# A change to a kernel

A Trainium2 kernel in raw Bass. Each change is traced through the code before it is run; then its result is given, and at the end why.

## The inputs

From the reference program:

~~~python
kernel_name = 'mk_xattn_ffn_d1_seqx_r8_f188b9'
~~~

The reference program's inputs, by name, type and shape:

~~~text
x: float32 [8, 128, 256]
ctx_2048: float32 [8, 128, 256]
L0_xattn_time_decay: float32 [256]
L0_xattn_time_first: float32 [256]
L0_ffn_norm_w: float32 [256]
L0_ffn_gate_w: float32 [32, 256]
L0_ffn_w13: float32 [32, 256, 256]
L0_ffn_w2: float32 [32, 128, 256]
L0_ffn_shared_gate_w: float32 [256, 128]
L0_ffn_shared_up_w: float32 [256, 128]
L0_ffn_shared_down_w: float32 [128, 256]
~~~

## The kernel

This version passes the check below. Parts that the changes do not touch are left out, as marked.

~~~python
import concourse.bass as bass
from concourse import mybir
from contextlib import ExitStack
F32 = mybir.dt.float32
BF16 = mybir.dt.bfloat16
I32 = mybir.dt.int32
U32 = mybir.dt.uint32
ALU = mybir.AluOpType
ACT = mybir.ActivationFunctionType
AX = mybir.AxisListType
P = 128
B, T, C = 8, 128, 256
E, K, F = 32, 4, 128
CAP = 2 * B * T * K // E
HC = C // P
ROWS_E = B * T
LN_EPS, RMS_EPS = 1e-5, 1e-6
EXP_LN = 6
PICKS = B * T * K
RW = C + 2 * K
OUTSIDE = 16384
U_MAX = 60.0
POOL_SUMS = (1, 3, 6)
FIRST = 2
W2L = 4
W13L = 8
EARLY = 8
XB = 6
AHEAD = 2
BITS = 16
SHARED_AFTER = 5
YB = 8
def xattn_moe(nc, x, ctx_in, time_decay, time_first, norm_w, gate_w, w13, w2, sh_gate, sh_up, sh_down, out):
    ctx = ExitStack()
    with ctx:
        def sb(name, shape, dt=F32):
            return ctx.enter_context(nc.sbuf_tensor(name, shape, dt))
        def sem(name):
            return ctx.enter_context(nc.semaphore(name))
        rows_in = nc.dram_tensor("rows_in", (E * ROWS_E, RW), F32, kind="Internal").ap()
        rows_out = nc.dram_tensor("rows_out", (PICKS, C), F32, kind="Internal").ap()
        last_rows = nc.dram_tensor("last_rows", (E, C), F32, kind="Internal").ap()
        x_all = sb("x_all", [P, B, C])
        v_all = sb("v_all", [P, B, C])
        base_all = sb("base_all", [P, B, C])
        gu_all = sb("gu_all", [P, 2, B, T])
        w_all = sb("w_all", [P, B, K])
        slot_all = sb("slot_all", [P, B, K], I32)
        tags = sb("tags", [P, B, 2 * K])
        beyond = sb("beyond", [P, B, K])
        fits = sb("fits", [P, B, K])
        last_all = sb("last_all", [P, B * K], I32)
        late_all = sb("late_all", [P, B * K], I32)
        halves = sb("halves", [P, E])
        bit = sb("bit", [P, E])
        big = sb("big", [P, E // BITS], I32)
        slot_max = sb("slot_max", [P, 1])
# ... lines 58 to 62 left out
        iota_e = sb("iota_e", [P, E])
# ... lines 64 to 87 left out
        S = sb("S", [P, 2, 2, HC, T])
        ND = sb("ND", [P, 2, 2, HC, T])
        ln_den = sb("ln_den", [P, 2, HC, T])
        R0 = sb("R0", [P, 2, HC, T])
        DR = sb("DR", [P, 2, HC, T])
        R = sb("R", [P, 2, HC, T])
        Y = sb("Y", [P, 2, HC, T])
# ... lines 95 to 104 left out
        n_row = sb("n_row", [P, B, RW])
        hT = sb("hT", [P, 2, HC, T])
        top8 = sb("top8", [P, 2, 8])
        idx8 = sb("idx8", [P, 2, 8], U32)
        nmax = sb("nmax", [P, 2, 1])
        ew = sb("ew", [P, B, K])
        esum = sb("esum", [P, B])
        rsum = sb("rsum", [P, B])
        onehot = sb("onehot", [P, 2, K, E])
        mask = sb("mask", [P, B, E], BF16)
        slots = sb("slots", [P, 2, E])
        picked = sb("picked", [P, 2, K, E])
        last_idx = sb("last_idx", [P, 2], I32)
        late_row = sb("late_row", [P, C])
        w13_all = sb("w13_all", [P, E, HC, 2, F])
        w2_all = sb("w2_all", [P, E, C])
        xg = [sb(f"xg{q}", [P, 2, RW]) for q in range(XB)]
        own = sb("own", [P, E, 2, K])
        owned = sb("owned", [P, E, 2])
        pick_idx = sb("pick_idx", [P, E, 2], I32)
        xT = sb("xT", [P, 2, HC, CAP])
        zeros = xT[:, :, :, :].rearrange("p j h s -> p (j h s)")[:, 0:2 * RW]
        sg = sb("sg", [P, 2, CAP])
        act_t = sb("act_t", [P, 2, CAP])
        sg_all = sb("sg_all", [P, B, T])
        yo = [w13_all[:, e].rearrange("p h a f -> p (h a f)").rearrange("p (a c) -> p a c", a=2) for e in range(E)]
        G = w2_all[:, :, :].rearrange("p (b k) c -> p b k c", b=B)
        res = v_all
        part = x_all[:, 0:2 * (K - 1), :].rearrange("p (n k) c -> p n k c", n=2)
        pool_part = n_row[:, :, :].rearrange("p b c -> p (b c)")[:, 0:(K - 1) * C].rearrange("p (k c) -> p k c", k=K - 1)
        bank = [ctx.enter_context(nc.psum_tensor(f"bank{i}", [P, 512], F32)) for i in range(8)]
        XT = [bank[j][:, :].rearrange("p (a h t) -> p a h t", a=2, h=HC) for j in range(2)]
        YT = [bank[2 + j][:, 0:C] for j in range(2)]
        NT = [bank[4 + j][:, 0:C].rearrange("p (h t) -> p h t", h=HC) for j in range(2)]
        LG = bank[6][:, 0:E]
        PO = bank[6][:, 64:64 + E]
        TOT = bank[6][:, 128:128 + E]
        SGU = bank[7][:, 0:2 * T].rearrange("p (a t) -> p a t", a=2)
        GWT = bank[7][:, 320:320 + HC * E].rearrange("p (h e) -> p h e", h=HC)
        COLT = bank[7][:, 256:256 + 3 * HC]
        FX = [bank[j][:, :].rearrange("p (h s) -> p h s", h=HC) for j in range(2)]
        FG = [bank[2 + j][:, :].rearrange("p (a s) -> p a s", a=2) for j in range(2)]
        FY = [bank[4 + j][:, :].rearrange("p (a c) -> p a c", a=2) for j in range(2)]
        names = """colT_ready cols6_done x0_in x1_in v0_in v1_in col_in gw_in sh_in sdn_in zero_set consts ident_set tri_set
            st1_done mv1_done low_done ve1_done rstd1_done nb1_done decay_e tf_clamped cols_done decay_done gwT_ready gwT_done
            ek_ready ekv_ready xt_ready col0_done scan_done nd_done ln_ready r0_ready dr_done recip_done y_ready yt_ready x1_ready st2_done
            mv2_done ve2_done rs2_done nm2_done one_rs2_done nb2_done n_ready base_ready nt_ready hT_ready lg_ready
            top_ready idx_done expert_ready nmax_done ew_ready rsum_done w_done tagged onehot_done mask_ready
            pos_ready slots_done picked_done slot_ready own_done owned_done pick_ready fits_done last_all_done last_set slot_max_done slot_top_done overflow_done fixed pickno_ready
            gu_ready gu_done sh_s sh_a tot_ready big_done bit_set halves_done beyond_done sh_y sh_b f_xt f_x f_g f_s f_a f_y f_yo tail_part res_ready weighted pool_part_done pool_res_ready""".split()
        s = {n: sem(n) for n in names}
        scattered = [sem(f"scattered{b}") for b in range(B)]
        w13_in = [sem(f"w13_in{g}") for g in range(W13L)]
        w2_in = [sem(f"w2_in{g}") for g in range(W2L)]
        xg_in = [sem(f"xg_in{q}") for q in range(XB)]
        row_out = [sem(f"row_out{q}") for q in range(YB)]
        gathered = [sem(f"gathered{b}") for b in range(B + 1)]
        last_stored = sem("last_stored")
        zeroed = [sem(f"zeroed{a}") for a in range(2)]
        last_in = sem("last_in")
        late_out = sem("late_out")
        out_done = sem("out_done")
        pool_out_done = sem("pool_out_done")
        def run(stages):
            for n in range(min(lag for lag, _ in stages), B + max(lag for lag, _ in stages)):
                for lag, stage in stages:
                    if 0 <= n - lag < B:
                        stage(n - lag, (n - lag) % 2)
        block = ctx.enter_context(nc.Block())
        @block.sync
        def _(sp):
# ... lines 176 to 186 left out
            def load_w13(g):
                sp.dma_start(w13_all[:, g * n:(g + 1) * n].rearrange("p e h a f -> p (e h) (a f)"),
                             w13[g * n:(g + 1) * n].rearrange("e (h p) f -> p (e h) f", p=P)).then_inc(w13_in[g], 16)
            def load_w2(g):
                sp.dma_start(w2_all[:, g * m:(g + 1) * m, :], w2[g * m:(g + 1) * m].rearrange("e p c -> p e c"))\
                    .then_inc(w2_in[g], 16)
# ... lines 193 to 200 left out
                load_w13(g)
                if g % 2 == 0:
                    load_w2(g // 2)
            def load_rows(e):
                sp.dma_start(xg[e % XB][:, :, :],
                             rows_in[e * ROWS_E:e * ROWS_E + CAP, :].rearrange("(a p) c -> p a c", p=P))\
                    .then_inc(xg_in[e % XB], 16)
            for b in range(B):
                sp.wait_ge(scattered[b], 16 * K)
            for e in range(XB):
                load_rows(e)
            for e in range(E):
                if e + XB < E:
                    sp.wait_ge(s["f_xt"], e + 1)
                    sp.wait_ge(s["own_done"], e + 1)
                    load_rows(e + XB)
                if e % 2 == 0 and EARLY + e // 2 < W13L:
                    load_w13(EARLY + e // 2)
                    if (EARLY + e // 2) % 2 == 0:
                        load_w2((EARLY + e // 2) // 2)
            sp.wait_ge(s["f_yo"], E)
            sp.dma_start(last_rows.rearrange("(o e) c -> o e c", o=1),
                         w13_all[P - 1:P, :, 1].rearrange("p e a f -> p e (a f)")).then_inc(last_stored, 16)
            ov = out.rearrange("b t c -> t b c")
            for q in range(YB):
                sp.wait_ge(row_out[q], 32 * E // YB)
            sp.wait_ge(s["fixed"], 1)
            picks = rows_out.rearrange("(b p k) c -> b p k c", b=B, k=K)
            for b in range(B):
                for n, ks in enumerate((slice(0, K),) if b < B - 1 else (slice(0, K // 2), slice(K // 2, K))):
                    sp.dma_start(G[:, b, ks], picks[b, :, ks, :]).then_inc(gathered[b + n], 16)
            mine = [b for b in range(B) if b not in POOL_SUMS]
            for n, b in enumerate(mine):
                sp.wait_ge(s["res_ready"], n + 1)
                sp.dma_start(ov[:, b:b + 1, :], res[:, b:b + 1, :]).then_inc(out_done, 16)
            sp.wait_ge(out_done, 16 * len(mine))
            sp.wait_ge(last_stored, 16)
        @block.gpsimd
        def _(pool):
# ... lines 240 to 249 left out
                      allow_small_or_imprecise_dtypes=True).then_inc(s["consts"], 1)
            pool.iota(slot0[:, :], [[ROWS_E, E]], base=0, channel_multiplier=0,
                      allow_small_or_imprecise_dtypes=True).then_inc(s["consts"], 1)
            pool.iota(tags[:, :, K:2 * K], [[T * K, B], [1, K]], base=-OUTSIDE, channel_multiplier=K,
                      allow_small_or_imprecise_dtypes=True).then_inc(s["pickno_ready"], 1)
            pool.wait_ge(s["ident_set"], 1)
            pool.affine_select(out=ident[:, :], in_=ident[:, :], compare_op=ALU.not_equal, fill=1.0, base=0,
# ... lines 257 to 264 left out
                pool.tensor_scalar(odd, odd, float(1 << (1 << i)), None, ALU.mult).then_inc(s["bit_set"], 1)
# ... lines 266 to 271 left out
            def norm_scales(b, j):
                pool.wait_ge(s["ve2_done"], b + 1)
                pool.tensor_tensor(rs2[:, j, :], ve2[:, j, :], neg_half[:, 0:2], ALU.pow).then_inc(s["rs2_done"], 1)
            def scatter(b, j):
                pool.wait_ge(zeroed[0], 16 * E // 2)
                if b:
                    pool.wait_ge(zeroed[1], 16 * E // 2)
                pool.wait_ge(s["n_ready"], b + 1)
                pool.wait_ge(s["tagged"], b + 1)
                pool.wait_ge(s["slot_ready"], b + 1)
                for k in range(K):
                    pool.indirect_dma_start(rows_in, bass.IndirectOffsetOnAxis(ap=slot_all[:, b, k:k + 1], axis=0),
                                            n_row[:, b, :], None)\
                        .then_inc(scattered[b], 16)
            run([(2, norm_scales), (4, scatter)])
            pool.wait_ge(s["slot_max_done"], 1)
            pool.partition_all_reduce(slot_top[:, :], slot_max[:, :], P, bass.bass_isa.ReduceOp.max).then_inc(s["slot_top_done"], 1)
            def scatter_out(e, q):
                pool.wait_ge(s["f_yo"], e + 1)
                for a in range(2):
                    pool.indirect_dma_start(rows_out, bass.IndirectOffsetOnAxis(ap=pick_idx[:, e, a:a + 1], axis=0),
                                            yo[e][:, a, :], None, bounds_check=PICKS - 1, oob_is_err=False)\
                        .then_inc(row_out[q], 16)
            pool.wait_ge(s["overflow_done"], 1)
            pool.wait_ge(s["last_all_done"], 2)
            flag = pool.value_load(overflow[0:1, 0:1], min_val=0, max_val=1)
            for e in range(E):
                scatter_out(e, e % YB)
            with pool.If(flag != 0):
                pool.wait_ge(last_stored, 16)
                for m in range(B * K):
                    pool.tensor_copy(last_idx[:, 0:1], last_all[:, m:m + 1]).then_inc(s["last_set"], 1)
                    pool.tensor_copy(last_idx[:, 1:2], late_all[:, m:m + 1]).then_inc(s["last_set"], 1)
                    pool.wait_ge(s["last_set"], 2 * m + 2)
                    pool.indirect_dma_start(late_row[:, :], None, last_rows,
                                            bass.IndirectOffsetOnAxis(ap=last_idx[:, 0:1], axis=0),
                                            bounds_check=E - 1, oob_is_err=False).then_inc(last_in, 16)
                    pool.wait_ge(last_in, 16 * (m + 1))
                    pool.indirect_dma_start(rows_out, bass.IndirectOffsetOnAxis(ap=last_idx[:, 1:2], axis=0),
                                            late_row[:, :], None, bounds_check=PICKS - 1, oob_is_err=False)\
                        .then_inc(late_out, 16)
                    pool.wait_ge(late_out, 16 * (m + 1))
            pool.sem_inc(s["fixed"], 1)
            for n, b in enumerate(POOL_SUMS):
                for k in range(K):
                    src = base_all[:, b, :] if k == 0 else pool_part[:, k - 1, :]
                    dst = res[:, b, :] if k == K - 1 else pool_part[:, k, :]
                    pool.wait_ge(s["weighted"], K * n + k + 1)
                    if k:
                        pool.wait_ge(s["pool_part_done"], (K - 1) * n + k)
                    pool.tensor_tensor(dst, G[:, b, k, :], src, ALU.add)\
                        .then_inc(s["pool_res_ready" if k == K - 1 else "pool_part_done"], 1)
        @block.scalar
        def _(act):
            for m, vec in enumerate((time_decay, time_first, norm_w)):
# ... lines 327 to 343 left out
            def exp_k(b, j):
                act.wait_ge(s["nb1_done"], 1 if b < FIRST else 2)
                if b >= 2:
                    act.wait_ge(s["xt_ready"], b - 1)
                act.activation(ek[:, j, :], x_all[:, bass.ds(b, 1), :].rearrange("p o c -> p (o c)"), ACT.Exp,
                               bias=nb1[:, bass.ds(b, 1)], scale=rstd1[:, bass.ds(b, 1)]).then_inc(s["ek_ready"], 1)
# ... lines 350 to 371 left out
            def normed(b, j):
                act.wait_ge(s["nb2_done"], b + 1)
                act.activation(n_row[:, b, 0:C], x1[:, j, :], ACT.Identity, bias=nb2[:, j, 1:2],
                               scale=rs2[:, j, 1:2]).then_inc(s["n_ready"], 1)
            def base(b, j):
                act.wait_ge(s["one_rs2_done"], b + 1)
                act.activation(base_all[:, bass.ds(b, 1), :].rearrange("p o c -> p (o c)"), x1[:, j, :], ACT.Identity,
                               bias=nb2[:, j, 0:1], scale=one_rs2[:, j, :]).then_inc(s["base_ready"], 1)
            def normed_T(b, j):
                act.wait_ge(s["nt_ready"], b + 1)
                if b >= 2:
                    act.wait_ge(s["gu_ready"], b - 1)
                for h in range(HC):
                    act.activation(hT[:, j, h, :], NT[j][:, h, :], ACT.Copy, scale=nw[:, h:h + 1]).then_inc(s["hT_ready"], 1)
            def negative_max(b, j):
                act.wait_ge(s["top_ready"], b + 1)
                if b >= 2:
                    act.wait_ge(s["ew_ready"], b - 1)
                act.activation(nmax[:, j, :], top8[:, j, 0:1], ACT.Copy, scale=-1.0).then_inc(s["nmax_done"], 1)
            def pick_weights(b, j):
                act.wait_ge(s["nmax_done"], b + 1)
                act.activation(ew[:, b, :], top8[:, j, 0:K], ACT.Exp, bias=nmax[:, j, :],
                               accum_out=esum[:, b:b + 1]).then_inc(s["ew_ready"], 1)
            def tag_rows(b, j):
                act.wait_ge(s["expert_ready"], b + 1)
                act.activation(n_row[:, b, C:RW], tags[:, b, :], ACT.Copy).then_inc(s["tagged"], 1)
            def shared_to_sbuf(b, j):
                act.wait_ge(s["gu_ready"], b + 1)
                act.activation(gu_all[:, :, b, :], SGU, ACT.Copy).then_inc(s["gu_done"], 1)
            run([(-2, exp_k), (3, negative_max), (2, shifts), (2, normed), (3, pick_weights), (0, first_reciprocal),
                 (2, normed_T), (3, shared_to_sbuf), (3, tag_rows), (2, base)])
            act.wait_ge(s["gu_done"], B)
            act.activation(sg_all[:, :, :], gu_all[:, 0], ACT.Silu).then_inc(s["sh_s"], 1)
            def rows_to_sbuf(e, j):
                act.wait_ge(s["f_xt"], e + 1)
                for h in range(HC):
                    last = act.activation(xT[:, j, h, :], FX[j][:, h, :], ACT.Copy, scale=nw[:, h:h + 1])
                last.then_inc(s["f_x"], 1)
            def silu(e, j):
                act.wait_ge(s["f_g"], e + 1)
                act.activation(sg[:, j, :], FG[j][:, 0, :], ACT.Silu).then_inc(s["f_s"], 1)
            rows_to_sbuf(0, 0)
            for e in range(E):
                if e < E - 1:
                    rows_to_sbuf(e + 1, (e + 1) % 2)
                silu(e, e % 2)
            act.wait_ge(s["sh_b"], B // 2)
            act.wait_ge(s["w_done"], 1)
            for b in POOL_SUMS:
                act.wait_ge(gathered[b], 16)
                for k in range(K):
                    act.activation(G[:, b, k, :], G[:, b, k, :], ACT.Copy, scale=w_all[:, b, k:k + 1])\
                        .then_inc(s["weighted"], 1)
            ov = out.rearrange("b t c -> t b c")
            for n, b in enumerate(POOL_SUMS):
                act.wait_ge(s["pool_res_ready"], n + 1)
                act.dma_start(ov[:, b:b + 1, :], res[:, b:b + 1, :]).then_inc(pool_out_done, 16)
            act.wait_ge(pool_out_done, 16 * len(POOL_SUMS))
        @block.vector
        def _(dve):
            def first_shift(n, lo, hi):
                dve.wait_ge(s["mv1_done"], hi)
                dve.wait_ge(s["rstd1_done"], n + 1)
                dve.scalar_tensor_tensor(out=nb1[:, lo:hi], in0=mv1[:, lo:hi, 0], scalar=-1.0, in1=rstd1[:, lo:hi],
                                         op0=ALU.mult, op1=ALU.mult).then_inc(s["nb1_done"], 1)
# ... lines 437 to 457 left out
            def others_stats(b, j):
                if b == 0:
                    dve.wait_ge(s["x1_in"], 16)
                    first_stats(FIRST, B)
            def others_shift(b, j):
                if b == 0:
                    first_shift(1, FIRST, B)
            def times_v(b, j):
                if b in (0, FIRST):
                    dve.wait_ge(s["v1_in" if b else "v0_in"], 16)
                dve.wait_ge(s["ek_ready"], b + 1)
                dve.tensor_tensor(ekv[:, j, :], ek[:, j, :], v_all[:, b, :], ALU.mult).then_inc(s["ekv_ready"], 1)
# ... lines 470 to 500 left out
            def quotient(b, j):
                dve.wait_ge(s["recip_done"], b + 1)
                if b >= 2:
                    dve.wait_ge(s["yt_ready"], b - 1)
                dve.tensor_tensor(Y[:, j], ND[:, j, 1], R[:, j], ALU.mult).then_inc(s["y_ready"], 1)
            def residual(b, j):
                dve.wait_ge(s["yt_ready"], b + 1)
                if b >= 2:
                    dve.wait_ge(s["base_ready"], b - 1)
                dve.tensor_tensor(x1[:, j, :], YT[j], x_all[:, b, :], ALU.add).then_inc(s["x1_ready"], 1)
            def stats(b, j):
                dve.wait_ge(s["x1_ready"], b + 1)
                dve.bn_stats(st2[:, j, :], x1[:, j, :]).then_inc(s["st2_done"], 1)
# ... lines 514 to 531 left out
            def top_experts(b, j):
                dve.wait_ge(s["top_ready"], b + 1)
                dve.max_index(idx8[:, j, :], top8[:, j, :], LG).then_inc(s["idx_done"], 1)
            def expert_tags(b, j):
                dve.wait_ge(s["idx_done"], b + 1)
                dve.tensor_scalar(tags[:, b, 0:K], idx8[:, j, 0:K], 1.0, None, ALU.add).then_inc(s["expert_ready"], 1)
            def one_hot(b, j):
                dve.wait_ge(s["expert_ready"], b + 1)
                dve.tensor_tensor(onehot[:, j, :, :], iota_e[:, :].unsqueeze(1).to_broadcast([P, K, E]),
                                  tags[:, b, 0:K].unsqueeze(2).to_broadcast([P, K, E]), ALU.is_equal)\
                    .then_inc(s["onehot_done"], 1)
            def picks_mask(b, j):
                dve.wait_ge(s["onehot_done"], b + 1)
                with nc.allow_low_precision("zeros and ones"):
                    dve.tensor_reduce(mask[:, b, :], onehot[:, j, :, :].rearrange("p k e -> p e k"), AX.X, ALU.add)\
                        .then_inc(s["mask_ready"], 1)
            def next_slots(b, j):
                dve.wait_ge(s["pos_ready"], b + 1)
                dve.tensor_tensor(slots[:, j, :], PO, slot0[:, :], ALU.add).then_inc(s["slots_done"], 1)
            def picked_slots(b, j):
                dve.wait_ge(s["slots_done"], b + 1)
                dve.tensor_tensor(picked[:, j], onehot[:, j, :, :], slots[:, j, :].unsqueeze(1).to_broadcast([P, K, E]),
                                  ALU.mult).then_inc(s["picked_done"], 1)
            def slot_numbers(b, j):
                dve.wait_ge(s["picked_done"], b + 1)
                with nc.allow_low_precision("row numbers are whole numbers below 2^15"):
                    dve.tensor_reduce(slot_all[:, b, :], picked[:, j], AX.X, ALU.add).then_inc(s["slot_ready"], 1)
            run([(0, scan), (3, top_logits), (0, num_den), (3, top_experts), (1, newton_product), (3, expert_tags),
                 (1, newton_step), (3, one_hot), (1, quotient), (3, picks_mask), (-1, times_v), (-1, others_stats), (0, others_shift), (1, residual),
                 (3, next_slots), (1, stats), (3, picked_slots), (1, mean_var), (3, slot_numbers), (1, variances)])
            dve.wait_ge(s["sh_s"], 1)
            dve.tensor_tensor(sg_all[:, :, :], sg_all[:, :, :], gu_all[:, 1], ALU.mult).then_inc(s["sh_a"], 1)
            dve.wait_ge(s["tot_ready"], 1)
# ... lines 565 to 573 left out
                dve.wait_ge(s["base_ready"], 2 * c + 2)
                dve.tensor_tensor(base_all[:, 2 * c:2 * c + 2, :], base_all[:, 2 * c:2 * c + 2, :], FY[c % 2],
                                  ALU.add).then_inc(s["sh_b"], 1)
            dve.wait_ge(s["ew_ready"], B)
            dve.reciprocal(rsum[:, :], esum[:, :]).then_inc(s["rsum_done"], 1)
            dve.wait_ge(s["rsum_done"], 1)
            dve.tensor_tensor(w_all[:, :, :], ew[:, :, :], rsum[:, :].unsqueeze(2).to_broadcast([P, B, K]), ALU.mult)\
                .then_inc(s["w_done"], 1)
            dve.wait_ge(s["slot_ready"], B)
            dve.wait_ge(s["expert_ready"], B)
            dve.wait_ge(s["pickno_ready"], 1)
            dve.scalar_tensor_tensor(out=beyond[:, :, :], in0=tags[:, :, 0:K], scalar=float(-ROWS_E),
                                     in1=slot_all[:, :, :], op0=ALU.mult, op1=ALU.add).then_inc(s["beyond_done"], 1)
            dve.wait_ge(s["beyond_done"], 1)
            dve.tensor_reduce(slot_max[:, :], beyond[:, :, :].rearrange("p b k -> p (b k)"), AX.X, ALU.max)\
                .then_inc(s["slot_max_done"], 1)
            dve.tensor_scalar(fits[:, :, :], beyond[:, :, :], float(CAP - ROWS_E), float(OUTSIDE), ALU.is_lt, ALU.mult)\
                .then_inc(s["fits_done"], 1)
            dve.wait_ge(s["fits_done"], 1)
            dve.scalar_tensor_tensor(out=last_all[:, :].rearrange("p (b k) -> p b k", b=B), in0=fits[:, :, :], scalar=-1.0,
                                     in1=tags[:, :, 0:K], op0=ALU.add, op1=ALU.add).then_inc(s["last_all_done"], 1)
            dve.scalar_tensor_tensor(out=late_all[:, :].rearrange("p (b k) -> p b k", b=B), in0=fits[:, :, :],
                                     scalar=float(OUTSIDE), in1=tags[:, :, K:2 * K], op0=ALU.add, op1=ALU.add)\
                .then_inc(s["last_all_done"], 1)
            dve.wait_ge(s["slot_top_done"], 1)
            dve.tensor_scalar(overflow[:, :], slot_top[:, :], float(CAP - ROWS_E), None, ALU.is_ge)\
                .then_inc(s["overflow_done"], 1)
            def picks_of_slots(e):
                rows = xg[e % XB]
                dve.wait_ge(xg_in[e % XB], 16 * (e // XB + 1))
                dve.scalar_tensor_tensor(out=own[:, e], in0=rows[:, :, C:C + K], scalar=iota_e[:, e:e + 1],
                                         in1=rows[:, :, C + K:RW], op0=ALU.is_equal, op1=ALU.mult)\
                    .then_inc(s["own_done"], 1)
                dve.wait_ge(s["own_done"], e + 1)
                dve.tensor_reduce(owned[:, e], own[:, e], AX.X, ALU.add).then_inc(s["owned_done"], 1)
                dve.wait_ge(s["owned_done"], e + 1)
                dve.tensor_scalar(pick_idx[:, e, :], owned[:, e], float(OUTSIDE), None, ALU.add)\
                    .then_inc(s["pick_ready"], 1)
            def gated(e, j):
                dve.wait_ge(s["f_s"], e + 1)
                dve.tensor_tensor(act_t[:, j, :], sg[:, j, :], FG[j][:, 1, :], ALU.mult).then_inc(s["f_a"], 1)
            def rows_out_to_sbuf(e):
                dve.wait_ge(s["f_y"], e + 1)
                dve.tensor_copy(yo[e], FY[e % 2]).then_inc(s["f_yo"], 1)
            for e in range(AHEAD):
                picks_of_slots(e)
            for e in range(E):
# ... lines 621 to 623 left out
                if e + AHEAD < E:
                    picks_of_slots(e + AHEAD)
            rows_out_to_sbuf(E - 1)
            dve.wait_ge(s["sh_b"], B // 2)
            dve.wait_ge(s["w_done"], 1)
            mine = [b for b in range(B) if b not in POOL_SUMS]
            for n, b in enumerate(mine):
                dve.wait_ge(gathered[b], 16)
                for k in range(K):
                    src = base_all[:, b, :] if k == 0 else part[:, n % 2, k - 1, :]
                    dst = res[:, b, :] if k == K - 1 else part[:, n % 2, k, :]
                    if k:
                        dve.wait_ge(s["tail_part"], (K - 1) * n + k)
                    if b == B - 1 and k == K // 2:
                        dve.wait_ge(gathered[B], 16)
                    dve.scalar_tensor_tensor(out=dst, in0=G[:, b, k, :], scalar=w_all[:, b, k:k + 1], in1=src,
                                             op0=ALU.mult, op1=ALU.add)\
                        .then_inc(s["res_ready" if k == K - 1 else "tail_part"], 1)
        @block.tensor
        def _(pe):
            pe.wait_ge(s["ident_set"], 2)
# ... lines 645 to 743 left out
            def down_half(e, j, a):
                return nc.tensor.matmul(FY[j][:, a, :], act_t[:, j, a * P:(a + 1) * P], w2_all[:, e, :],
                                        start=True, stop=True)
# ... lines 747 to 754 left out
            def second(e):
                return flags[e // BITS] & (1 << e % BITS)
# ... lines 757 to 764 left out
_INS = ['x', 'ctx_2048', 'L0_xattn_time_decay', 'L0_xattn_time_first', 'L0_ffn_norm_w', 'L0_ffn_gate_w',
        'L0_ffn_w13', 'L0_ffn_w2', 'L0_ffn_shared_gate_w', 'L0_ffn_shared_up_w', 'L0_ffn_shared_down_w']
def kernel(**inputs):
# ... lines 768 to 773 left out
    for name in _INS:
        a = _np.ascontiguousarray(inputs[name])
        arrays[f"in_{name}_dram"] = a
        args.append(nc.dram_tensor(f"in_{name}_dram", a.shape, _mybir.dt.from_np(a.dtype), kind="ExternalInput").ap())
    args.append(nc.dram_tensor("out_dram", (B, T, C), _mybir.dt.float32, kind="ExternalOutput").ap())
# ... lines 779 to 782 left out
~~~

## The check

Each version is built for the chip and then run in the instruction-level simulator with its race detector on. The run must end, and the outputs must be finite and agree with the reference within bounds. A version can fail by a data race, a semaphore race, a deadlock, NaN or inf, wrong values, a read of memory that it has not written, or a refusal by the build. The simulator fills memory that was never written with NaN and refuses most reads of bytes that still belong to an earlier tile.

## Change 1, to the kernel above

~~~diff
--- before.py
+++ after.py
@@ -16,11 +16,13 @@
 ROWS_E = B * T
 LN_EPS, RMS_EPS = 1e-5, 1e-6
 EXP_LN = 6
-PICKS = B * T * K
-RW = C + 2 * K
+RW = C + 2 * K + 2
+TAG, EXPW, NORM, ROW = C, C + K, C + 2 * K, C + 2 * K + 1
+ACCS = 2
+SPARE = 2 * P
+ACC = SPARE + B * T
 OUTSIDE = 16384
 U_MAX = 60.0
-POOL_SUMS = (1, 3, 6)
 FIRST = 2
 W2L = 4
 W13L = 8
@@ -38,19 +40,19 @@
         def sem(name):
             return ctx.enter_context(nc.semaphore(name))
         rows_in = nc.dram_tensor("rows_in", (E * ROWS_E, RW), F32, kind="Internal").ap()
-        rows_out = nc.dram_tensor("rows_out", (PICKS, C), F32, kind="Internal").ap()
+        sums = nc.dram_tensor("sums", (ACCS * ACC, C), F32, kind="Internal").ap()
         last_rows = nc.dram_tensor("last_rows", (E, C), F32, kind="Internal").ap()
         x_all = sb("x_all", [P, B, C])
         v_all = sb("v_all", [P, B, C])
         base_all = sb("base_all", [P, B, C])
         gu_all = sb("gu_all", [P, 2, B, T])
-        w_all = sb("w_all", [P, B, K])
         slot_all = sb("slot_all", [P, B, K], I32)
-        tags = sb("tags", [P, B, 2 * K])
         beyond = sb("beyond", [P, B, K])
         fits = sb("fits", [P, B, K])
         last_all = sb("last_all", [P, B * K], I32)
         late_all = sb("late_all", [P, B * K], I32)
+        late_rows = sb("late_rows", [P, B, K])
+        spare = sb("spare", [P, ACCS, 2])
         halves = sb("halves", [P, E])
         bit = sb("bit", [P, E])
         big = sb("big", [P, E // BITS], I32)
@@ -107,15 +109,14 @@
         top8 = sb("top8", [P, 2, 8])
         idx8 = sb("idx8", [P, 2, 8], U32)
         nmax = sb("nmax", [P, 2, 1])
-        ew = sb("ew", [P, B, K])
         esum = sb("esum", [P, B])
-        rsum = sb("rsum", [P, B])
         onehot = sb("onehot", [P, 2, K, E])
         mask = sb("mask", [P, B, E], BF16)
         slots = sb("slots", [P, 2, E])
         picked = sb("picked", [P, 2, K, E])
         last_idx = sb("last_idx", [P, 2], I32)
         late_row = sb("late_row", [P, C])
+        late_sum = sb("late_sum", [P, C])
         w13_all = sb("w13_all", [P, E, HC, 2, F])
         w2_all = sb("w2_all", [P, E, C])
         xg = [sb(f"xg{q}", [P, 2, RW]) for q in range(XB)]
@@ -124,14 +125,13 @@
         pick_idx = sb("pick_idx", [P, E, 2], I32)
         xT = sb("xT", [P, 2, HC, CAP])
         zeros = xT[:, :, :, :].rearrange("p j h s -> p (j h s)")[:, 0:2 * RW]
+        zero_rows = zeros[:, 0:2 * C]
         sg = sb("sg", [P, 2, CAP])
         act_t = sb("act_t", [P, 2, CAP])
         sg_all = sb("sg_all", [P, B, T])
         yo = [w13_all[:, e].rearrange("p h a f -> p (h a f)").rearrange("p (a c) -> p a c", a=2) for e in range(E)]
-        G = w2_all[:, :, :].rearrange("p (b k) c -> p b k c", b=B)
-        res = v_all
-        part = x_all[:, 0:2 * (K - 1), :].rearrange("p (n k) c -> p n k c", n=2)
-        pool_part = n_row[:, :, :].rearrange("p b c -> p (b c)")[:, 0:(K - 1) * C].rearrange("p (k c) -> p k c", k=K - 1)
+        raw = [w2_all[:, e, :] for e in range(E)]
+        G = (x_all, v_all)
         bank = [ctx.enter_context(nc.psum_tensor(f"bank{i}", [P, 512], F32)) for i in range(8)]
         XT = [bank[j][:, :].rearrange("p (a h t) -> p a h t", a=2, h=HC) for j in range(2)]
         YT = [bank[2 + j][:, 0:C] for j in range(2)]
@@ -149,22 +149,23 @@
             st1_done mv1_done low_done ve1_done rstd1_done nb1_done decay_e tf_clamped cols_done decay_done gwT_ready gwT_done
             ek_ready ekv_ready xt_ready col0_done scan_done nd_done ln_ready r0_ready dr_done recip_done y_ready yt_ready x1_ready st2_done
             mv2_done ve2_done rs2_done nm2_done one_rs2_done nb2_done n_ready base_ready nt_ready hT_ready lg_ready
-            top_ready idx_done expert_ready nmax_done ew_ready rsum_done w_done tagged onehot_done mask_ready
+            top_ready idx_done expert_ready nmax_done ew_ready norm_done onehot_done mask_ready
             pos_ready slots_done picked_done slot_ready own_done owned_done pick_ready fits_done last_all_done last_set slot_max_done slot_top_done overflow_done fixed pickno_ready
-            gu_ready gu_done sh_s sh_a tot_ready big_done bit_set halves_done beyond_done sh_y sh_b f_xt f_x f_g f_s f_a f_y f_yo tail_part res_ready weighted pool_part_done pool_res_ready""".split()
+            gu_ready gu_done sh_s sh_a tot_ready big_done bit_set halves_done beyond_done sh_y sh_b f_xt f_x f_g f_s f_a f_y f_yo f_raw res_ready late_weighted""".split()
         s = {n: sem(n) for n in names}
         scattered = [sem(f"scattered{b}") for b in range(B)]
         w13_in = [sem(f"w13_in{g}") for g in range(W13L)]
         w2_in = [sem(f"w2_in{g}") for g in range(W2L)]
         xg_in = [sem(f"xg_in{q}") for q in range(XB)]
         row_out = [sem(f"row_out{q}") for q in range(YB)]
-        gathered = [sem(f"gathered{b}") for b in range(B + 1)]
+        sum_in = [sem(f"sum_in{c}") for c in range(B // 2)]
+        sums_zeroed = sem("sums_zeroed")
+        base_stored = sem("base_stored")
         last_stored = sem("last_stored")
         zeroed = [sem(f"zeroed{a}") for a in range(2)]
         last_in = sem("last_in")
         late_out = sem("late_out")
         out_done = sem("out_done")
-        pool_out_done = sem("pool_out_done")
         def run(stages):
             for n in range(min(lag for lag, _ in stages), B + max(lag for lag, _ in stages)):
                 for lag, stage in stages:
@@ -201,6 +202,9 @@
                 load_w13(g)
                 if g % 2 == 0:
                     load_w2(g // 2)
+            sp.dma_start(sums[0:SPARE].rearrange("(p a) c -> p (a c)", a=2), zero_rows).then_inc(sums_zeroed, 16)
+            sp.dma_start(sums[ACC:2 * ACC].rearrange("(p n a) c -> p n (a c)", p=P, a=2),
+                         zero_rows.unsqueeze(1).to_broadcast([P, ACC // (2 * P), 2 * C])).then_inc(sums_zeroed, 16)
             def load_rows(e):
                 sp.dma_start(xg[e % XB][:, :, :],
                              rows_in[e * ROWS_E:e * ROWS_E + CAP, :].rearrange("(a p) c -> p a c", p=P))\
@@ -209,31 +213,32 @@
                 sp.wait_ge(scattered[b], 16 * K)
             for e in range(XB):
                 load_rows(e)
+            sp.wait_ge(s["sh_b"], B // 2)
+            sp.dma_start(sums[SPARE:ACC].rearrange("(b p) c -> p b c", p=P), base_all[:, :, :]).then_inc(base_stored, 16)
             for e in range(E):
                 if e + XB < E:
                     sp.wait_ge(s["f_xt"], e + 1)
-                    sp.wait_ge(s["own_done"], e + 1)
+                    sp.wait_ge(s["f_yo"], e + 1)
                     load_rows(e + XB)
                 if e % 2 == 0 and EARLY + e // 2 < W13L:
                     load_w13(EARLY + e // 2)
                     if (EARLY + e // 2) % 2 == 0:
                         load_w2((EARLY + e // 2) // 2)
-            sp.wait_ge(s["f_yo"], E)
-            sp.dma_start(last_rows.rearrange("(o e) c -> o e c", o=1),
-                         w13_all[P - 1:P, :, 1].rearrange("p e a f -> p e (a f)")).then_inc(last_stored, 16)
+            sp.wait_ge(s["f_raw"], E)
+            sp.dma_start(last_rows.rearrange("(o e) c -> o e c", o=1), w2_all[P - 1:P, :, :]).then_inc(last_stored, 16)
             ov = out.rearrange("b t c -> t b c")
             for q in range(YB):
                 sp.wait_ge(row_out[q], 32 * E // YB)
             sp.wait_ge(s["fixed"], 1)
-            picks = rows_out.rearrange("(b p k) c -> b p k c", b=B, k=K)
-            for b in range(B):
-                for n, ks in enumerate((slice(0, K),) if b < B - 1 else (slice(0, K // 2), slice(K // 2, K))):
-                    sp.dma_start(G[:, b, ks], picks[b, :, ks, :]).then_inc(gathered[b + n], 16)
-            mine = [b for b in range(B) if b not in POOL_SUMS]
-            for n, b in enumerate(mine):
-                sp.wait_ge(s["res_ready"], n + 1)
-                sp.dma_start(ov[:, b:b + 1, :], res[:, b:b + 1, :]).then_inc(out_done, 16)
-            sp.wait_ge(out_done, 16 * len(mine))
+            for c in range(B // 2):
+                for a in range(ACCS):
+                    lo = a * ACC + SPARE + 2 * c * T
+                    sp.dma_start(G[a][:, 2 * c:2 * c + 2, :], sums[lo:lo + 2 * T].rearrange("(b p) c -> p b c", p=P))\
+                        .then_inc(sum_in[c], 16)
+            for c in range(B // 2):
+                sp.wait_ge(s["res_ready"], c + 1)
+                sp.dma_start(ov[:, 2 * c:2 * c + 2, :], G[0][:, 2 * c:2 * c + 2, :]).then_inc(out_done, 16)
+            sp.wait_ge(out_done, 16 * B // 2)
             sp.wait_ge(last_stored, 16)
         @block.gpsimd
         def _(pool):
@@ -250,7 +255,9 @@
                       allow_small_or_imprecise_dtypes=True).then_inc(s["consts"], 1)
             pool.iota(slot0[:, :], [[ROWS_E, E]], base=0, channel_multiplier=0,
                       allow_small_or_imprecise_dtypes=True).then_inc(s["consts"], 1)
-            pool.iota(tags[:, :, K:2 * K], [[T * K, B], [1, K]], base=-OUTSIDE, channel_multiplier=K,
+            pool.iota(n_row[:, :, ROW:RW], [[T, B], [1, 1]], base=SPARE, channel_multiplier=1,
+                      allow_small_or_imprecise_dtypes=True).then_inc(s["pickno_ready"], 1)
+            pool.iota(spare[:, :, :], [[ACC, ACCS], [P, 2]], base=0, channel_multiplier=1,
                       allow_small_or_imprecise_dtypes=True).then_inc(s["pickno_ready"], 1)
             pool.wait_ge(s["ident_set"], 1)
             pool.affine_select(out=ident[:, :], in_=ident[:, :], compare_op=ALU.not_equal, fill=1.0, base=0,
@@ -277,7 +284,8 @@
                 if b:
                     pool.wait_ge(zeroed[1], 16 * E // 2)
                 pool.wait_ge(s["n_ready"], b + 1)
-                pool.wait_ge(s["tagged"], b + 1)
+                pool.wait_ge(s["ew_ready"], b + 1)
+                pool.wait_ge(s["norm_done"], b + 1)
                 pool.wait_ge(s["slot_ready"], b + 1)
                 for k in range(K):
                     pool.indirect_dma_start(rows_in, bass.IndirectOffsetOnAxis(ap=slot_all[:, b, k:k + 1], axis=0),
@@ -288,17 +296,22 @@
             pool.partition_all_reduce(slot_top[:, :], slot_max[:, :], P, bass.bass_isa.ReduceOp.max).then_inc(s["slot_top_done"], 1)
             def scatter_out(e, q):
                 pool.wait_ge(s["f_yo"], e + 1)
+                if e >= ACCS:
+                    pool.wait_ge(row_out[(e - ACCS) % YB], 32 * ((e - ACCS) // YB + 1))
                 for a in range(2):
-                    pool.indirect_dma_start(rows_out, bass.IndirectOffsetOnAxis(ap=pick_idx[:, e, a:a + 1], axis=0),
-                                            yo[e][:, a, :], None, bounds_check=PICKS - 1, oob_is_err=False)\
-                        .then_inc(row_out[q], 16)
+                    pool.indirect_dma_start(sums, bass.IndirectOffsetOnAxis(ap=pick_idx[:, e, a:a + 1], axis=0),
+                                            yo[e][:, a, :], None, compute_op=ALU.add).then_inc(row_out[q], 16)
             pool.wait_ge(s["overflow_done"], 1)
             pool.wait_ge(s["last_all_done"], 2)
             flag = pool.value_load(overflow[0:1, 0:1], min_val=0, max_val=1)
+            pool.wait_ge(sums_zeroed, 32)
+            pool.wait_ge(base_stored, 16)
             for e in range(E):
                 scatter_out(e, e % YB)
             with pool.If(flag != 0):
                 pool.wait_ge(last_stored, 16)
+                for q in range(YB):
+                    pool.wait_ge(row_out[q], 32 * E // YB)
                 for m in range(B * K):
                     pool.tensor_copy(last_idx[:, 0:1], last_all[:, m:m + 1]).then_inc(s["last_set"], 1)
                     pool.tensor_copy(last_idx[:, 1:2], late_all[:, m:m + 1]).then_inc(s["last_set"], 1)
@@ -307,20 +320,13 @@
                                             bass.IndirectOffsetOnAxis(ap=last_idx[:, 0:1], axis=0),
                                             bounds_check=E - 1, oob_is_err=False).then_inc(last_in, 16)
                     pool.wait_ge(last_in, 16 * (m + 1))
-                    pool.indirect_dma_start(rows_out, bass.IndirectOffsetOnAxis(ap=last_idx[:, 1:2], axis=0),
-                                            late_row[:, :], None, bounds_check=PICKS - 1, oob_is_err=False)\
-                        .then_inc(late_out, 16)
+                    pool.tensor_scalar(late_sum[:, :], late_row[:, :], n_row[:, m // K, EXPW + m % K:EXPW + m % K + 1],
+                                       n_row[:, m // K, NORM:NORM + 1], ALU.mult, ALU.mult).then_inc(s["late_weighted"], 1)
+                    pool.wait_ge(s["late_weighted"], m + 1)
+                    pool.indirect_dma_start(sums, bass.IndirectOffsetOnAxis(ap=last_idx[:, 1:2], axis=0),
+                                            late_sum[:, :], None, compute_op=ALU.add).then_inc(late_out, 16)
                     pool.wait_ge(late_out, 16 * (m + 1))
             pool.sem_inc(s["fixed"], 1)
-            for n, b in enumerate(POOL_SUMS):
-                for k in range(K):
-                    src = base_all[:, b, :] if k == 0 else pool_part[:, k - 1, :]
-                    dst = res[:, b, :] if k == K - 1 else pool_part[:, k, :]
-                    pool.wait_ge(s["weighted"], K * n + k + 1)
-                    if k:
-                        pool.wait_ge(s["pool_part_done"], (K - 1) * n + k)
-                    pool.tensor_tensor(dst, G[:, b, k, :], src, ALU.add)\
-                        .then_inc(s["pool_res_ready" if k == K - 1 else "pool_part_done"], 1)
         @block.scalar
         def _(act):
             for m, vec in enumerate((time_decay, time_first, norm_w)):
@@ -390,16 +396,13 @@
                 act.activation(nmax[:, j, :], top8[:, j, 0:1], ACT.Copy, scale=-1.0).then_inc(s["nmax_done"], 1)
             def pick_weights(b, j):
                 act.wait_ge(s["nmax_done"], b + 1)
-                act.activation(ew[:, b, :], top8[:, j, 0:K], ACT.Exp, bias=nmax[:, j, :],
+                act.activation(n_row[:, b, EXPW:EXPW + K], top8[:, j, 0:K], ACT.Exp, bias=nmax[:, j, :],
                                accum_out=esum[:, b:b + 1]).then_inc(s["ew_ready"], 1)
-            def tag_rows(b, j):
-                act.wait_ge(s["expert_ready"], b + 1)
-                act.activation(n_row[:, b, C:RW], tags[:, b, :], ACT.Copy).then_inc(s["tagged"], 1)
             def shared_to_sbuf(b, j):
                 act.wait_ge(s["gu_ready"], b + 1)
                 act.activation(gu_all[:, :, b, :], SGU, ACT.Copy).then_inc(s["gu_done"], 1)
             run([(-2, exp_k), (3, negative_max), (2, shifts), (2, normed), (3, pick_weights), (0, first_reciprocal),
-                 (2, normed_T), (3, shared_to_sbuf), (3, tag_rows), (2, base)])
+                 (2, normed_T), (3, shared_to_sbuf), (2, base)])
             act.wait_ge(s["gu_done"], B)
             act.activation(sg_all[:, :, :], gu_all[:, 0], ACT.Silu).then_inc(s["sh_s"], 1)
             def rows_to_sbuf(e, j):
@@ -410,23 +413,18 @@
             def silu(e, j):
                 act.wait_ge(s["f_g"], e + 1)
                 act.activation(sg[:, j, :], FG[j][:, 0, :], ACT.Silu).then_inc(s["f_s"], 1)
+            def last_to_sbuf(e):
+                act.wait_ge(s["f_y"], e + 1)
+                act.activation(raw[e][P - 32:P, :], FY[e % 2][P - 32:P, 1, :], ACT.Copy).then_inc(s["f_raw"], 1)
+            act.wait_ge(sums_zeroed, 32)
             rows_to_sbuf(0, 0)
             for e in range(E):
                 if e < E - 1:
                     rows_to_sbuf(e + 1, (e + 1) % 2)
                 silu(e, e % 2)
-            act.wait_ge(s["sh_b"], B // 2)
-            act.wait_ge(s["w_done"], 1)
-            for b in POOL_SUMS:
-                act.wait_ge(gathered[b], 16)
-                for k in range(K):
-                    act.activation(G[:, b, k, :], G[:, b, k, :], ACT.Copy, scale=w_all[:, b, k:k + 1])\
-                        .then_inc(s["weighted"], 1)
-            ov = out.rearrange("b t c -> t b c")
-            for n, b in enumerate(POOL_SUMS):
-                act.wait_ge(s["pool_res_ready"], n + 1)
-                act.dma_start(ov[:, b:b + 1, :], res[:, b:b + 1, :]).then_inc(pool_out_done, 16)
-            act.wait_ge(pool_out_done, 16 * len(POOL_SUMS))
+                if e:
+                    last_to_sbuf(e - 1)
+            last_to_sbuf(E - 1)
         @block.vector
         def _(dve):
             def first_shift(n, lo, hi):
@@ -534,11 +532,12 @@
                 dve.max_index(idx8[:, j, :], top8[:, j, :], LG).then_inc(s["idx_done"], 1)
             def expert_tags(b, j):
                 dve.wait_ge(s["idx_done"], b + 1)
-                dve.tensor_scalar(tags[:, b, 0:K], idx8[:, j, 0:K], 1.0, None, ALU.add).then_inc(s["expert_ready"], 1)
+                dve.tensor_scalar(n_row[:, b, TAG:TAG + K], idx8[:, j, 0:K], 1.0, None, ALU.add)\
+                    .then_inc(s["expert_ready"], 1)
             def one_hot(b, j):
                 dve.wait_ge(s["expert_ready"], b + 1)
                 dve.tensor_tensor(onehot[:, j, :, :], iota_e[:, :].unsqueeze(1).to_broadcast([P, K, E]),
-                                  tags[:, b, 0:K].unsqueeze(2).to_broadcast([P, K, E]), ALU.is_equal)\
+                                  n_row[:, b, TAG:TAG + K].unsqueeze(2).to_broadcast([P, K, E]), ALU.is_equal)\
                     .then_inc(s["onehot_done"], 1)
             def picks_mask(b, j):
                 dve.wait_ge(s["onehot_done"], b + 1)
@@ -556,9 +555,12 @@
                 dve.wait_ge(s["picked_done"], b + 1)
                 with nc.allow_low_precision("row numbers are whole numbers below 2^15"):
                     dve.tensor_reduce(slot_all[:, b, :], picked[:, j], AX.X, ALU.add).then_inc(s["slot_ready"], 1)
+            def pick_norm(b, j):
+                dve.wait_ge(s["ew_ready"], b + 1)
+                dve.reciprocal(n_row[:, b, NORM:NORM + 1], esum[:, b:b + 1]).then_inc(s["norm_done"], 1)
             run([(0, scan), (3, top_logits), (0, num_den), (3, top_experts), (1, newton_product), (3, expert_tags),
                  (1, newton_step), (3, one_hot), (1, quotient), (3, picks_mask), (-1, times_v), (-1, others_stats), (0, others_shift), (1, residual),
-                 (3, next_slots), (1, stats), (3, picked_slots), (1, mean_var), (3, slot_numbers), (1, variances)])
+                 (3, next_slots), (1, stats), (3, picked_slots), (1, mean_var), (3, slot_numbers), (3, pick_norm), (1, variances)])
             dve.wait_ge(s["sh_s"], 1)
             dve.tensor_tensor(sg_all[:, :, :], sg_all[:, :, :], gu_all[:, 1], ALU.mult).then_inc(s["sh_a"], 1)
             dve.wait_ge(s["tot_ready"], 1)
@@ -574,15 +576,10 @@
                 dve.wait_ge(s["base_ready"], 2 * c + 2)
                 dve.tensor_tensor(base_all[:, 2 * c:2 * c + 2, :], base_all[:, 2 * c:2 * c + 2, :], FY[c % 2],
                                   ALU.add).then_inc(s["sh_b"], 1)
-            dve.wait_ge(s["ew_ready"], B)
-            dve.reciprocal(rsum[:, :], esum[:, :]).then_inc(s["rsum_done"], 1)
-            dve.wait_ge(s["rsum_done"], 1)
-            dve.tensor_tensor(w_all[:, :, :], ew[:, :, :], rsum[:, :].unsqueeze(2).to_broadcast([P, B, K]), ALU.mult)\
-                .then_inc(s["w_done"], 1)
             dve.wait_ge(s["slot_ready"], B)
             dve.wait_ge(s["expert_ready"], B)
-            dve.wait_ge(s["pickno_ready"], 1)
-            dve.scalar_tensor_tensor(out=beyond[:, :, :], in0=tags[:, :, 0:K], scalar=float(-ROWS_E),
+            dve.wait_ge(s["pickno_ready"], 2)
+            dve.scalar_tensor_tensor(out=beyond[:, :, :], in0=n_row[:, :, TAG:TAG + K], scalar=float(-ROWS_E),
                                      in1=slot_all[:, :, :], op0=ALU.mult, op1=ALU.add).then_inc(s["beyond_done"], 1)
             dve.wait_ge(s["beyond_done"], 1)
             dve.tensor_reduce(slot_max[:, :], beyond[:, :, :].rearrange("p b k -> p (b k)"), AX.X, ALU.max)\
@@ -591,30 +588,36 @@
                 .then_inc(s["fits_done"], 1)
             dve.wait_ge(s["fits_done"], 1)
             dve.scalar_tensor_tensor(out=last_all[:, :].rearrange("p (b k) -> p b k", b=B), in0=fits[:, :, :], scalar=-1.0,
-                                     in1=tags[:, :, 0:K], op0=ALU.add, op1=ALU.add).then_inc(s["last_all_done"], 1)
-            dve.scalar_tensor_tensor(out=late_all[:, :].rearrange("p (b k) -> p b k", b=B), in0=fits[:, :, :],
-                                     scalar=float(OUTSIDE), in1=tags[:, :, K:2 * K], op0=ALU.add, op1=ALU.add)\
-                .then_inc(s["last_all_done"], 1)
+                                     in1=n_row[:, :, TAG:TAG + K], op0=ALU.add, op1=ALU.add).then_inc(s["last_all_done"], 1)
+            dve.scalar_tensor_tensor(out=late_rows[:, :, :], in0=beyond[:, :, :], scalar=float(CAP - ROWS_E),
+                                     in1=n_row[:, :, ROW:RW].to_broadcast([P, B, K]), op0=ALU.is_ge, op1=ALU.mult)\
+                .then_inc(s["fits_done"], 1)
+            dve.wait_ge(s["fits_done"], 2)
+            dve.tensor_scalar(late_all[:, :], late_rows[:, :, :].rearrange("p b k -> p (b k)"), spare[:, 0, 0:1], None,
+                              ALU.max).then_inc(s["last_all_done"], 1)
             dve.wait_ge(s["slot_top_done"], 1)
             dve.tensor_scalar(overflow[:, :], slot_top[:, :], float(CAP - ROWS_E), None, ALU.is_ge)\
                 .then_inc(s["overflow_done"], 1)
             def picks_of_slots(e):
                 rows = xg[e % XB]
                 dve.wait_ge(xg_in[e % XB], 16 * (e // XB + 1))
-                dve.scalar_tensor_tensor(out=own[:, e], in0=rows[:, :, C:C + K], scalar=iota_e[:, e:e + 1],
-                                         in1=rows[:, :, C + K:RW], op0=ALU.is_equal, op1=ALU.mult)\
+                dve.scalar_tensor_tensor(out=own[:, e], in0=rows[:, :, TAG:TAG + K], scalar=iota_e[:, e:e + 1],
+                                         in1=rows[:, :, EXPW:EXPW + K], op0=ALU.is_equal, op1=ALU.mult)\
                     .then_inc(s["own_done"], 1)
+                dve.scalar_tensor_tensor(out=pick_idx[:, e, :], in0=rows[:, :, ROW], scalar=float(e % ACCS * ACC),
+                                         in1=spare[:, e % ACCS, :], op0=ALU.add, op1=ALU.max).then_inc(s["pick_ready"], 1)
                 dve.wait_ge(s["own_done"], e + 1)
                 dve.tensor_reduce(owned[:, e], own[:, e], AX.X, ALU.add).then_inc(s["owned_done"], 1)
-                dve.wait_ge(s["owned_done"], e + 1)
-                dve.tensor_scalar(pick_idx[:, e, :], owned[:, e], float(OUTSIDE), None, ALU.add)\
-                    .then_inc(s["pick_ready"], 1)
             def gated(e, j):
                 dve.wait_ge(s["f_s"], e + 1)
                 dve.tensor_tensor(act_t[:, j, :], sg[:, j, :], FG[j][:, 1, :], ALU.mult).then_inc(s["f_a"], 1)
             def rows_out_to_sbuf(e):
                 dve.wait_ge(s["f_y"], e + 1)
-                dve.tensor_copy(yo[e], FY[e % 2]).then_inc(s["f_yo"], 1)
+                dve.wait_ge(s["owned_done"], e + 1)
+                for a in range(2):
+                    last = dve.tensor_scalar(yo[e][:, a, :], FY[e % 2][:, a, :], owned[:, e, a:a + 1],
+                                             xg[e % XB][:, a, NORM:NORM + 1], ALU.mult, ALU.mult)
+                last.then_inc(s["f_yo"], 1)
             for e in range(AHEAD):
                 picks_of_slots(e)
             for e in range(E):
@@ -624,21 +627,10 @@
                 if e + AHEAD < E:
                     picks_of_slots(e + AHEAD)
             rows_out_to_sbuf(E - 1)
-            dve.wait_ge(s["sh_b"], B // 2)
-            dve.wait_ge(s["w_done"], 1)
-            mine = [b for b in range(B) if b not in POOL_SUMS]
-            for n, b in enumerate(mine):
-                dve.wait_ge(gathered[b], 16)
-                for k in range(K):
-                    src = base_all[:, b, :] if k == 0 else part[:, n % 2, k - 1, :]
-                    dst = res[:, b, :] if k == K - 1 else part[:, n % 2, k, :]
-                    if k:
-                        dve.wait_ge(s["tail_part"], (K - 1) * n + k)
-                    if b == B - 1 and k == K // 2:
-                        dve.wait_ge(gathered[B], 16)
-                    dve.scalar_tensor_tensor(out=dst, in0=G[:, b, k, :], scalar=w_all[:, b, k:k + 1], in1=src,
-                                             op0=ALU.mult, op1=ALU.add)\
-                        .then_inc(s["res_ready" if k == K - 1 else "tail_part"], 1)
+            for c in range(B // 2):
+                dve.wait_ge(sum_in[c], 16 * ACCS)
+                dve.tensor_tensor(G[0][:, 2 * c:2 * c + 2, :], G[0][:, 2 * c:2 * c + 2, :], G[1][:, 2 * c:2 * c + 2, :],
+                                  ALU.add).then_inc(s["res_ready"], 1)
         @block.tensor
         def _(pe):
             pe.wait_ge(s["ident_set"], 2)
~~~

### Trace

1. The hunks, in order.
- Constants: `RW` goes from 264 to 266, with columns TAG=256, EXPW=260, NORM=264, ROW=265. `SPARE`=256, `ACC`=1280, `ACCS`=2.
- DRAM: `rows_out` becomes `sums` (2560 rows).
- SBUF: `w_all`, `tags`, `ew`, `rsum` go; `late_rows`, `spare`, `late_sum` come. `G` is now `x_all` and `v_all`; `raw` aliases `w2_all`.
- Semaphores: `norm_done`, `f_raw`, `late_weighted`, `sum_in`, `sums_zeroed`, `base_stored` are new.
- SP: zeroes `sums`, stores the base, reloads on `f_yo`, has a new tail.
- Pool: two iotas, accumulating scatters, late weighting.
- ACT: exponentials go straight to `n_row`; `last_to_sbuf` reads FY.
- DVE: tags and norm go to `n_row`, token rows become indices, `yo` is weighted, the tail is one add per pair of blocks.

2. Is every byte of `sums` written before an accumulate? Rows 0..255 come from the first zero DMA and 1280..2559 from the second: 128 partitions × 5 × 2 rows = 1280. Rows 256..1279 come from `base_all`. Pool waits `sums_zeroed` at 32 and `base_stored` at 16. `zero_rows` is 512 of the 532 columns of `zeros`. ACT waits `sums_zeroed` before overwriting xT. All three ranges are covered.

3. Indices. ROW is 256+128b+p, and `spare` is 1280·acc + 128a + p. A used slot in accumulator 1 gives ROW+1280, at least 1536, above the spare maximum 1535. In accumulator 0 it is at least 256, above 255. An empty slot has ROW 0, so the max picks its spare row. Within an expert each token appears once and spare rows differ by a and p. Both DMAs of an expert therefore hit distinct rows, as the Trainium skill's DMA page requires of accumulating scatters.

4. Can two accumulates meet? e=0 uses accumulator 0, e=1 uses 1. e=2 waits `row_out[0]` at 32; e=10 waits `row_out[0]` at 64; e=31 waits `row_out[5]` (29%8) at 32·4=128. e=8 increments `row_out[0]` only after e=2's wait on it has passed in program order. The late branch waits for every `row_out` at 128. No overlap.

5. Does `pick_norm` create a cycle? DVE trip n=b+3 waits `ew_ready` b+1. ACT reaches `pick_weights(b)` after `shifts(b+1)` and `normed(b+1)`, whose inputs come from DVE trip b+2 and Pool's `norm_scales(b+1)`, in Pool trip b+3. Pool's preceding `scatter(b-1)` waits `norm_done` b, from DVE trip b+2. `exp_k(b+5)` wants `xt_ready` b+4, which DVE's `scan(b+3)` presumably needs too (scan is left out), with its `times_v` done one trip earlier. No edge turns back in the printed lines.

6. Is ROW written before `scatter`? Pool does not wait `pickno_ready`. Both iotas precede the ident `affine_select`, whose completion PE awaits by `pe.wait_ge(s["ident_set"], 2)`; PE's transposes lead to `n_ready`, which Pool awaits. Each Q7 core works in order and that semaphore needs all eight. TAG is complete through `slot_ready`, EXPW through `ew_ready`, NORM through `norm_done`. The scattered row is whole.

7. SP's reload: `load_rows(e+6)` waits `f_yo` e+1. DVE at trip e picks e+2, loaded once `f_yo` reached e-3, earlier by several trips. The new late reader, `xg[e % XB][:, a, NORM:NORM + 1]`, finishes before `f_yo`. At e=25 the last load is expert 31. The wait for `sh_b` ahead of the loop is met by DVE work that precedes any expert. EARLY equals W13L, so no weight load sits behind it. That closes without deadlock.

8. `yo`: multiplying by `owned` and NORM gives exp/esum, the old weight. `owned_done` is awaited. `pick_idx(e)` is issued on DVE before the `f_yo` instruction, and the queue is strict FIFO. Empty rows multiply by 0. Could FY hold NaN in a skipped second half? The shared pass reads the whole of FY[c % 2], so both banks were filled before the experts; stale values are finite.

9. `raw[e]` overwrites `w2_all[e]` partitions 96..127 after `f_y`, when the matmul that read those weights is done. Who protects FY(e) against the matmul of e+2? PE gains no `f_raw` wait. `last_to_sbuf(e)` stands on ACT before `silu(e+2)`; `f_s` at e+3 releases `gated(e+2)`, whose act_t feeds `down_half(e+2)`. ACT is FIFO, so the read is finished first. The PE wait lines are left out, but the operand needs that product.

10. ACT and DVE both read FY[e % 2]: `last_to_sbuf(e)` and `rows_out_to_sbuf(e)` are each released by `f_y`, with nothing between them. Bytes overlap in partitions 96..127, columns 256..511. No write is involved, so the data cannot differ by order in a byte-level sense. The Trainium skill's PSUM page does say that ScalarE and VectorE reads of one bank and quadrant collide on hardware. If the check counts read against read, this is a bank conflict on expert 0 already. Whether its detector does is not shown; this stays the main open risk.

11. The late branch. Partitions that fit have `last_all` near 16384, out of bounds, so the gather leaves their `late_row` alone. The new `tensor_scalar(late_sum[:, :], late_row[:, :], ...)` reads all partitions. No printed line fills `late_row`; some Pool setup is left out. On a chip, NaN there would go to spare rows p, never read back by the tail. It matters only with `flag != 0`, more than 256 picks for an expert against an average of 128. Late indices are otherwise token rows or distinct spare rows, and `late_weighted` orders product and DMA.

12. Tail: `fixed` follows all late adds, `row_out` is full at 128. `sum_in[c]` receives 2×16 and is awaited at 32. `x_all` and `v_all` have no readers left by then. Four stores give `out_done` 64 = 16·8//2. The last-row DMA reads [1, 32, 256] after `f_raw` 32.

13. Operands: two fp32 [P,1] scalars on DVE and Pool, one PSUM input per DVE op, Pool away from PSUM, and accumulate issued from Pool, which the DMA page permits. SBUF growth is under 1 KiB per partition.

14. Weighing: no write-involved hazard, lost count or index error was found. The riskiest new access is the ACT read of FY. Its reuse is closed by `dve.wait_ge(s["f_s"], e + 1)` behind the ACT queue order; its overlap with the DVE read remains open. The `late_row` read depends on overflow. The forecast leans to a pass, with a bank conflict as the chief alternative.

Verdict before the run: it passes the check (chance of passing: 62 in 100).

### Result

The version failed with a data race.

~~~text
PsumBankConflict: PSUM bank conflict (core 0): DVE READ(bank4) and the earlier Activation READ(bank4) both use PSUM bank 4, partitions 96-127, and nothing orders them: the earlier instruction is Activation instruction #140 and engine DVE is only synchronized with Activation instructions through #139.
Prior Instruction I-1434 : ACT Activation wait:S[f_y]>=1 out=[dt.float32@w2_all_set+786432:[[8192, 32], [1, 256]]] in=[dt.float32@bank4_set+49408:[[512, 32], [1, 256]], 0, 1, 0] func=ActivationFunctionType.Copy  update:S[f_raw]++1
Current Instruction I-2133 : DVE TensorScalarPtr wait:S[owned_done]>=1 out=[dt.float32@w13_all_set:[[16384, 128], [1, 256]]] in=[dt.float32@bank4_set:[[512, 128], [1, 256]], dt.float32@owned_set:[[64, 128], [1, 1]], dt.float32@xg0_set+264:[[532, 128], [1, 1]]] op0=AluOpType.mult reverse0=False op1=AluOpType.mult reverse1=False apply_transpose=False is_tensor_scalar_addr=False is_scalar_tensor_tensor=False is_tensor_tensor_scan=False negate_second_output=False 
~~~

## Trying a fix

Step 10 found this: I-1434, `last_to_sbuf(0)` on Activation, and I-2133, `rows_out_to_sbuf(0)` on DVE, read bank 4, partitions 96-127, unordered. The added `act.activation(raw[e]...)` set it off. DVE must wait for `f_raw`; every expert uses this function, so both FY banks are covered.

~~~diff
--- before.py
+++ after.py
@@ -614,4 +614,5 @@
             def rows_out_to_sbuf(e):
                 dve.wait_ge(s["f_y"], e + 1)
+                dve.wait_ge(s["f_raw"], e + 1)
                 dve.wait_ge(s["owned_done"], e + 1)
                 for a in range(2):
~~~

The count `e + 1` of `f_raw` arrives only when expert e's Activation read has finished, so the DVE read follows it, and `f_yo` now covers both reads. ACT issues `last_to_sbuf(e - 1)` after `silu(e)`, which needs no `f_yo` of expert e - 1 by the printed lines, so a cycle is unlikely; the left-out PE and DVE lines decide. The accumulating scatters and the tail are barely exercised yet and could show a second fault. Chance of passing: 83 in 100.

The patched version passed the check.

The run confirms the repair: in the simulator's check (the patched version was not run on a chip) each pair of reads is now ordered, and nothing behind it failed. The wait cures the fault. It gives up the overlap of the two reads. The forecast's cycle remark rested partly on left-out PE and DVE lines; the run ended without deadlock.

## Why change 1 failed

The Trainium skill's PSUM page gives the rule that decides the case: two engines must not access one bank and 32-partition quadrant at once, reads against reads included, even at disjoint columns. Before the change, DVE was the only printed reader of `FY` in the expert loop, so no wait between readers was needed. On a chip, reads that overlap in time raise `PSUM_COLLISION` and mostly return wrong data, by that page.

The trace in hindsight. The forecast of a pass was wrong. Step 10 found the missing order on expert 0 and kept it as the main open risk. Its sentence "No write is involved, so the data cannot differ by order in a byte-level sense" speaks only of which read comes first, not of reads that overlap in time. Step 10 also left open whether the detector counts such a pair; the message shows that it does. Step 14 then let the absence of a write outweigh an unordered pair certain in the code. Step 10 names only the overlapping columns 256..511. The reported DVE read is the a=0 half, whose columns do not overlap; bank and quadrant decide.

Step 5 has a slip. In Pool's trip b+3, `norm_scales(b+1)` runs before `scatter(b-1)`. The preceding one is `scatter(b-2)`, which needs `norm_done` at b-1. Its conclusion is unaffected.

The `late_row` doubt of step 11 stands in lines that the repair does not touch. The patched version passed, but nothing printed shows whether that branch ran.

To carry over. When a change adds a second engine as reader or writer of a PSUM bank, look for a wait, or a chain of waits, between the two engines' accesses for each bank and 32-partition quadrant that both touch, even if both only read and their columns are disjoint. A shared wait on the producer does not order them.
